# A change to a kernel

A Trainium2 kernel in raw Bass. Each change is traced through the code before it is run; then its result is given, and at the end why.

## The inputs

From the reference program:

~~~python
kernel_name = 'mk_vit_tower_d1_tok_img256_r4_ccaee5'
~~~

The reference program's inputs, by name, type and shape:

~~~text
x: float32 [4, 64, 56, 56]
L0_tok_w1: float32 [192, 64]
L0_tok_b1: float32 [192]
L0_tok_w2: float32 [64, 64]
L0_tok_b2: float32 [64]
L0_tok_pos_emb: float32 [7, 7]
L0_attn_Wq: float32 [64, 64]
L0_attn_Wk: float32 [64, 64]
L0_attn_Wv: float32 [64, 64]
L0_ffn_Wr: float32 [64, 8]
L0_ffn_br: float32 [8]
L0_ffn_W1: float32 [8, 64, 128]
L0_ffn_b1: float32 [8, 128]
L0_ffn_W2: float32 [8, 128, 64]
L0_ffn_b2: float32 [8, 64]
L0_ffn_gamma: float32 [64]
L0_ffn_beta: float32 [64]
~~~

## The kernel

This version passes the check below. Parts that the changes do not touch are left out, as marked.

~~~python
import math
import numpy as np
import concourse.bass as bass
from concourse import mybir
from contextlib import ExitStack
F32 = mybir.dt.float32
F16 = mybir.dt.float16
BF16 = mybir.dt.bfloat16
I32 = mybir.dt.int32
LOW = F16
ALU = mybir.AluOpType
ACT = mybir.ActivationFunctionType
AX = mybir.AxisListType
B, C, HT = 4, 64, 56
WS, NH = 4, 8
WT = WS * WS
NTOK = HT * HT
NW = HT // WS
NPAIR = NW * NW // 2
TILES = -(-NTOK // 128)
UT = 5
UPB = TILES // UT
UNITS = B * UPB
UP = UT * 4
UC = UP * WT
UTOK = UT * 128
HF = UTOK // 2
NE, NF = 8, 128
EPS = 1e-5
RW = HT + 2
RAWW = 6 + HT * RW + 2
KC = 448
NKC = NTOK // KC
CAPACITY = float(math.ceil(B * NTOK * 1.25 / NE))
HEAD_ROWS = 20
C_ID, C_REP, C_HEAD, C_PAR, C_WIN, C_EDGE = 0, 128, 384, 392, 408, 410
C_RANK = C_EDGE + TILES * WT
C_DIAG = C_RANK + NE
C_END = C_DIAG + B
# ... lines 40 to 67 left out
W_END = 722
def vit_tower(nc, x, wts, Wq, Wk, Wv, Wr, br, W1, b1_t, W2, fb2, gamma, beta, cst, out, tok):
    ctx = ExitStack()
    with ctx:
        def sb(name, shape, dt=F32):
            return ctx.enter_context(nc.sbuf_tensor(name, shape, dt))
        def sem(name):
            return ctx.enter_context(nc.semaphore(name))
        bank = [ctx.enter_context(nc.psum_tensor(f"bank{i}", [128, 512], F32)) for i in range(8)]
# ... lines 77 to 81 left out
        cs = sb("cs", [128, C_END])
# ... lines 83 to 96 left out
        def cut(n, dt=F32):
            words = n if dt in (F32, I32) else -(-n // 2)
            a = scr[:, at[0]:at[0] + words]
            at[0] += words
            assert at[0] <= 22300, at[0]
            return a if dt == F32 else a.bitcast(dt)
# ... lines 103 to 121 left out
        GROUP = 5
        NP = 2 * GROUP
        CLOSE = TILES + GROUP + 2
        TAIL = 2
        LEAD = 34
        JOBS = 3
# ... lines 128 to 157 left out
        b2s = cut(B * C).rearrange("p (b c) -> p b c", c=C)
        wq2, wk2, wv2 = (sb(n, [64, 128]) for n in ("wq2", "wk2", "wv2"))
        an = sb("an", [128, 128])
        a3 = sb("a3", [128, 3, 128], BF16)
        wvx = sb("wvx", [128, 66])
        sc = sb("sc", [128, 4])
        wr = sb("wr", [64, NE])
        brr = sb("brr", [B, NE])
        gar, ber = (sb(n, [128, C]) for n in ("gar", "ber"))
        ones = sb("ones", [128, 128])
        S = {n: sem(n) for n in (
            "consts_loaded",
            "win_weights_loaded",
            "glob_weights_loaded",
            "expert_weights_loaded",
            "band_ordered",
# ... lines 174 to 204 left out
            "tokens_transposed",
            "tokens_t_copied",
            "window_phase_done",
            "glob_weights_centred",
            "glob_products_ready",
            "product_max_ready",
            "product_part_ready",
            "job_computed",
            "job_used",
# ... lines 214 to 245 left out
        class Chain:
            def __init__(self, eng, name):
                self.eng, self.sem, self.n = eng, S[name], 0
            def __call__(self, ins, lag=0, meanwhile=None):
                self.n += 1
                ins.then_inc(self.sem, 1)
                if meanwhile:
                    meanwhile()
                if self.n > lag:
                    self.eng.wait_ge(self.sem, self.n - lag)
        def halves(ap):
            return ap.rearrange("p (n q) -> p n q", q=WT)
        def bc(ap, shape):
            return ap.to_broadcast(shape)
        def tk(ap, c=C):
            return ap.rearrange("p (t c) -> p t c", c=c)
        def unit_tiles(u):
            return slice(u * UT, u * UT + UT)
# ... lines 264 to 286 left out
        def band_rows(u):
            s_ = u % UPB
            return list(range(8 * UT * s_ // NW, min(NW, 8 * UT * (s_ + 1) // NW)))
        def band(b, a_):
            return (out[b].rearrange("(a i b j) c -> a b i (j c)", a=NW, i=WS, b=NW)[a_],
                    tok[b].rearrange("(n i j) c -> n i (j c)", i=WS, j=WS)[a_ * NW:(a_ + 1) * NW])
        def job_bank(idx):
            return bank[5 + idx % JOBS]
        SIDES = ((0, 2), (1, 3, 4))
        SIDE_AT = (0, 256)
        def hidden_at(i):
            side = next(z for z in range(2) if i in SIDES[z])
            return SIDE_AT[side] + 128 * SIDES[side].index(i)
        def chosen(n):
            return bank[7 if n == 1 else 1]
        @block.sync
        def _(sp):
            def load_x(b):
                head = HEAD_ROWS if b == 0 else 0
                image = []
                for hf in range(2):
                    off = 4 * (1 - hf)
                    image.append(raw[b % 2][64 * hf:64 * hf + 64, off:off + HT * RW].rearrange("p (r c) -> p r c", c=RW))
                    if head:
                        sp.dma_start(image[hf][:, 0:head, 0:HT], x[b, :, 2:2 + head, :]).then_inc(S["image_head_loaded"], 16)
                for hf, im in enumerate(image):
                    sp.dma_start(im[:, head:HT - 2, 0:HT], x[b, :, 2 + head:HT, :]).then_inc(S[f"image_loaded{b % 2}"], 16)
                    sp.dma_start(im[:, HT - 2:HT, 0:HT], x[b, :, 0:2, :]).then_inc(S[f"image_loaded{b % 2}"], 16)
            sp.dma_start(wt[:, :], wts).then_inc(S["win_weights_loaded"], 16)
            load_x(0)
            load_x(1)
            for d, s in ((wq2, Wq), (wk2, Wk), (wv2, Wv)):
                for hf in range(2):
                    sp.dma_start(d[:, 64 * hf:64 * hf + 64], s).then_inc(S["glob_weights_loaded"], 16)
            sp.dma_start(wr[:, :], Wr).then_inc(S["glob_weights_loaded"], 16)
            sp.dma_start(brr[:, :], br.to_broadcast([B, NE])).then_inc(S["glob_weights_loaded"], 16)
            sp.dma_start(gar[:, :], gamma.to_broadcast([128, C])).then_inc(S["glob_weights_loaded"], 16)
            sp.dma_start(ber[:, :], beta.to_broadcast([128, C])).then_inc(S["glob_weights_loaded"], 16)
            for b in range(2, B):
                sp.wait_ge(S["band_ordered"], NW * (b - 1))
# ... lines 327 to 333 left out
            def bands(u):
                sp.wait_ge(S[f"tokens_out{u % 2}"], 16 * (u // 2 + 1))
                for a_ in band_rows(u)[0::2 if u == UNITS - 1 else 1]:
                    dst, src = band(u // UPB, a_)
                    sp.dma_start(dst, src).then_inc(S["out_stored"], 16)
# ... lines 339 to 346 left out
        NW1 = 16
        NW2 = 16 * (6 + 4)
        @block.gpsimd
        def _(g):
# ... lines 351 to 362 left out
            def wrap(b, r0=0, r1=HT):
                if r1 < HT:
                    g.wait_ge(S["image_head_loaded"], 32)
                else:
                    g.wait_ge(S[f"image_loaded{b % 2}"], 64 * (b // 2 + 1))
                rows = raw[b % 2][64:128, 0:HT * RW].rearrange("p (r c) -> p r c", c=RW)
                ch(g.tensor_copy(rows[:, r0:r1, HT:HT + 2], rows[:, r0:r1, 0:2]))
            def order(b, wi):
                band = raw[b % 2][:, 6 + wi * WS * RW:6 + (wi + 1) * WS * RW].rearrange("p (i c) -> p i c", c=RW)
                src = band[:, :, 0:56].rearrange("p i (m q) -> p m i q", q=8)[:, :, :, 0:4]
                at0 = b * UPB * UC + wi * (NW // 2) * WT
                dst = xw[:, at0:at0 + (NW // 2) * WT].rearrange("p (m i q) -> p m i q", i=WS, q=WS)
                g.tensor_copy(dst, src).then_inc(S["band_ordered"], 1)
                g.wait_ge(S["band_ordered"], NW * b + wi + 1)
            def v_mask(u):
                g.wait_ge(S["repeated_copied"], u + 1)
                if u >= 2:
                    g.wait_ge(S["win_out_ready"], u - 1)
                for q in range(2):
                    r = slice(32 * q, 32 * q + 32)
                    g.tensor_tensor(vb[u % 2][r, :, 16 * q:16 * q + 16], rs[r, :].rearrange("p (n c) -> p n c", c=16),
                                    bc(cs[r, C_PAR:C_PAR + 16].rearrange("p (o c) -> p o c", o=1), [32, 48, 16]), ALU.mult).then_inc(S["values_placed_pool"], 1)
                    g.wait_ge(S["values_placed_pool"], 2 * u + q + 1)
            def s_shift(u):
                g.wait_ge(S["scores_max_ready"], 2 * u + 2)
                s = s1.rearrange("p (n k) -> p n k", k=WT)
                g.tensor_tensor(s, s, bc(mx.rearrange("p (n o) -> p n o", o=1), [128, UT * NH, WT]), ALU.subtract).then_inc(S["scores_shifted"], 1)
                g.wait_ge(S["scores_shifted"], u + 1)
            def p_norm(u):
                g.wait_ge(S["win_exp_ready"], 2 * u + 2)
                g.tensor_tensor(pn.rearrange("p (n k) -> p n k", k=WT), pn.rearrange("p (n k) -> p n k", k=WT),
                                bc(rden.rearrange("p (n o) -> p n o", o=1), [128, UT * NH, WT]), ALU.mult).then_inc(S["win_probs_ready"], 1)
                g.wait_ge(S["win_probs_ready"], u + 1)
            def root(n, stats):
                var, y = (stats[:, k * UT:(k + 1) * UT] for k in (3, 4))
                g.wait_ge(S["variance_ready"], n + 1)
                g.tensor_tensor(y, var, nhalf[:, :], ALU.pow).then_inc(S["root_ready"], 1)
            wrap(0, 0, HEAD_ROWS)
            for wi in range(NW):
                if wi == HEAD_ROWS // WS - 1:
                    wrap(0, HEAD_ROWS)
                order(0, wi)
                if wi == 5:
                    g.wait_ge(S["win_weights_loaded"], NW1)
                    g.tensor_tensor(bias[:, :, :], cs[:, C_EDGE:C_EDGE + TILES * WT].rearrange("p (t k) -> p t k", k=WT),
                                    bc(posq.rearrange("p (o k) -> p o k", o=1), [128, TILES, WT]), ALU.add).then_inc(S["setup_done"], 1)
                    g.wait_ge(S["setup_done"], 2)
            for u in range(UNITS + 3):
                if 1 <= u <= UNITS:
                    s_shift(u - 1)
                if u >= 3:
                    root(u - 3, ln_s[:, :])
                if 1 <= u <= UNITS:
                    p_norm(u - 1)
                if u < UNITS:
                    v_mask(u)
                    b, s_ = u // UPB + 1, u % UPB
                    if b < B:
                        if s_ == 0:
                            wrap(b)
                        for wi in range(3 * s_, min(NW, 3 * s_ + 3)):
                            order(b, wi)
            g.wait_ge(S["product_max_ready"], 1)
            g.partition_all_reduce(sc[:, 1:2], sc[:, 0:1], 128, bass.bass_isa.ReduceOp.max).then_inc(S["product_max_ready"], 1)
            def add_beta(i):
                g.wait_ge(S["expert_input_ready"], i + 1)
                hu = h[:, unit_tiles(i), :]
                ch(g.tensor_tensor(hu, hu, bc(ber[:, :].rearrange("p (o c) -> p o c", o=1), [128, UT, C]), ALU.add))
            g.wait_ge(S["glob_weights_loaded"], NW2)
            for i in range(UNITS - 2):
                root(UNITS + i, ln_s[:, :])
                add_beta(i)
            root(2 * UNITS - 2, ln_s[:, :])
            add_beta(UNITS - 2)
            root(2 * UNITS - 1, ln_s[:, :])
            add_beta(UNITS - 1)
            def out_rest(u):
                g.wait_ge(S["out_normed"], u + 1)
                y3 = tk(y2[u % 2])
                ch(g.tensor_tensor(y3, y3, bc(gar[:, :].rearrange("p (o c) -> p o c", o=1), [128, UT, C]), ALU.mult))
                if u >= 2:
                    g.wait_ge(S[f"tokens_out{u % 2}"], 16 * (u // 2))
                g.tensor_tensor(yo[u % 2], y3, h[:, unit_tiles(u), :], ALU.add).then_inc(S["out_ready"], 1)
                g.wait_ge(S["out_ready"], u + 1)
            def add_second_bias(u):
                g.wait_ge(S["expert_input_transposed"], u + 1)
                g.wait_ge(S["second_weights_ready"], 2 * (u // UPB) + 2)
                x3u = x3[:, unit_tiles(u), :]
                g.tensor_tensor(x3u, x3u, bc(b2s[:, u // UPB, :].rearrange("p (o c) -> p o c", o=1), [128, UT, C]), ALU.add).then_inc(S["residual_biased"], 1)
            add_second_bias(0)
            add_second_bias(1)
# ... lines 454 to 461 left out
        def _(a):
            ch = Chain(a, "scalar_chain")
            a.dma_start(cs[:, :], cst).then_inc(S["consts_loaded"], 16)
            a.wait_ge(S["win_weights_loaded"], NW1)
            a.wait_ge(S["consts_loaded"], 16)
            ch(a.activation(bqs[:, :], bqc, ACT.Copy, scale=float(1 / math.sqrt(C / NH))))
            def x_copy(u):
                b, s_ = u // UPB, u % UPB
                a.wait_ge(S["band_ordered"], NW * b + min(NW, -(-UP * (s_ + 1) // (NW // 2))))
                if u >= 2:
                    a.wait_ge(S["qkv_ready"], u - 1)
                a.activation(xu[u % 2][:, 0:UC], xw[:, u * UC:(u + 1) * UC], ACT.Copy).then_inc(S["x_copied"], 1)
            a.wait_ge(S["buffers_zeroed"], 1)
            x_copy(0)
            for u in range(UNITS + 4):
# ... lines 477 to 515 left out
                if u < UNITS:
# ... lines 517 to 519 left out
                    for q in range(2, 4):
                        r = slice(32 * q, 32 * q + 32)
                        for par in range(2):
                            c0 = 16 * q + 8 * par
                            a.activation(vb[u % 2][r, :, c0:c0 + 8], rs[r, :].rearrange("p (n c) -> p n c", c=16)[:, :, 8 * par:8 * par + 8], ACT.Copy,
                                         scale=cs[r, C_WIN + par:C_WIN + par + 1]).then_inc(S["values_placed_act"], 1)
                if 0 <= g < UNITS:
                    a.wait_ge(S["tokens_transposed"], g + 1)
                    a.activation(xt[:, g * UTOK:(g + 1) * UTOK], bank[2][:, :].bitcast(F16)[:, 0:UTOK], ACT.Copy).then_inc(S["tokens_t_copied"], 1)
                if u + 1 < UNITS:
                    x_copy(u + 1)
            a.wait_ge(S["product_part_ready"], 3)
            a.wait_ge(S["window_phase_done"], 1)
            def q_high(i, hf, idx):
                if i >= 3 and hf == 0:
                    a.wait_ge(S["energies_ready"], 2 * TILES * (i - 2))
                a.wait_ge(S["job_computed"], idx + 1)
                a.activation(qh[i % 3][:, HF * hf:HF * hf + HF], job_bank(idx)[:, 0:HF], ACT.Copy).then_inc(S["query_high"], 1)
            def unnorm(i):
                a.wait_ge(S["step_added"], (i + 1) * TILES)
                if i >= 1:
                    a.wait_ge(S["job_computed"], finish_job[i - 1] + 1)
                for hf in range(2):
                    r = slice(64 * hf, 64 * hf + 64)
                    a.activation(un[r, HF * hf:HF * hf + HF], bank[4][r, 0:HF], ACT.Copy).then_inc(S["sums_copied"], 1)
            for g in range(-LEAD, UNITS * TILES):
# ... lines 546 to 548 left out
                if g >= 0:
# ... lines 550 to 553 left out
                    for hf in range(2):
                        a.wait_ge(S["energies_ready"], 2 * g + hf + 1)
                        a.activation(p32[g % NP][:, HF * hf:HF * hf + HF], bank[(2 * g + hf) % 4][:, 0:HF], ACT.Exp, scale=sc[:, 1:2]).then_inc(S["exp_ready"], 1)
            unnorm(UNITS - 1)
            def pick_expert(n, e0, e1):
                for e in range(e0, e1):
                    m = n * NE + e
                    if m >= 2 * NE:
                        a.wait_ge(S["expert_added"], m - NE + 1)
                    a.activation(pick[e], ident, ACT.Copy, scale=cf[:, m:m + 1]).then_inc(S["diagonal_ready"], 1)
# ... lines 564 to 594 left out
        def _(t):
# ... lines 596 to 599 left out
            for u in range(UNITS + 4):
                e, f, d, g = u - 1, u - 2, u - 3, u - 4
                if 0 <= e < UNITS:
# ... lines 603 to 606 left out
                    for p in range(UP):
                        tt, q = p // 4, p % 4
                        l = t.matmul(bank[5 + tt // 4][32 * q:32 * q + 32, tt % 4 * 128:tt % 4 * 128 + 128],
                                     qb[e % 2][:, p, :], km[:, p, :, :], start=True, stop=True)
                    l.then_inc(S["win_scores_ready"], 1)
                if 0 <= d < UNITS:
# ... lines 613 to 620 left out
                    t.wait_ge(S["repeated_copied"], min(f + 2, UNITS))
                    for i in range(UT):
                        l = t.transpose(bank[3 + i // 4][:, i % 4 * 128:i % 4 * 128 + 128], pn[:, i * 128:i * 128 + 128], ident)
                    l.then_inc(S["probs_transposed"], 1)
                if u < UNITS:
                    t.wait_ge(S["x_copied"], u + 1)
                    if u >= 1:
                        t.wait_ge(S["queries_placed"], 2 * u)
                        t.wait_ge(S["keys_biased"], u)
                        t.wait_ge(S["values_biased"], u)
                    if u >= 3:
                        t.wait_ge(S["win_out_picked"], u - 2)
                    if u >= 5:
                        t.wait_ge(S["tokens_t_copied"], u - 4)
                    t.matmul(bank[0][:, 0:UC], wqb, xw[:, u * UC:(u + 1) * UC], start=True, stop=True)
                    t.matmul(bank[1][:, 0:UC], wkb, xw[:, u * UC:(u + 1) * UC], start=True, stop=True)
                    for j in range(3):
                        l = t.matmul(bank[2][:, 128 * j:128 * j + 128], xu[u % 2][:, 128 * j:128 * j + 128], wvb, start=True, stop=True)
                    l.then_inc(S["qkv_ready"], 1)
                if 0 <= d < UNITS:
                    t.wait_ge(S["win_out_t_copied"], d + 1)
                    for j in range(3):
                        l = t.matmul(bank[7][:, 128 * j:128 * j + 128], ots[:, 128 * j:128 * j + 128], w2b, start=True, stop=True)
                    l.then_inc(S["projection_ready"], 1)
                if u < UNITS:
                    t.wait_ge(S["values_biased"], u + 1)
                    if f >= 0:
                        t.wait_ge(S["probs_t_copied"], 2 * f + 2)
                    if u >= 1:
                        t.wait_ge(S["repeated_copied"], u)
                    for j in range(8):
                        for q in range(4):
                            l = t.matmul(bank[3 + j // 4][32 * q:32 * q + 32, j % 4 * 96:j % 4 * 96 + 96], cs[:, C_REP + 32 * j:C_REP + 32 * j + 32],
                                         v2.rearrange("p (n c) -> p n c", c=C)[:, :, 16 * q:16 * q + 16], start=True, stop=True)
                    l.then_inc(S["values_repeated"], 1)
                if 0 <= g < UNITS:
                    t.wait_ge(S["tokens_normed"], g + 1)
                    t.wait_ge(S["values_biased"], min(u + 1, UNITS))
                    if g >= 1:
                        t.wait_ge(S["tokens_t_copied"], g)
                    for i in range(UT):
                        l = t.transpose(bank[2][:, :].bitcast(F16)[:, i * 128:i * 128 + 128], xnu[:, i, :], id16[:, :])
                    l.then_inc(S["tokens_transposed"], 1)
                if 0 <= f < UNITS:
                    t.wait_ge(S["probs_t_copied"], 2 * f + 2)
                    t.wait_ge(S["values_placed_pool"], 2 * f + 2)
                    t.wait_ge(S["values_placed_act"], 4 * f + 4)
                    if u < UNITS:
                        t.wait_ge(S["queries_placed"], 2 * u + 2)
                        t.wait_ge(S["keys_biased"], u + 1)
                    if f >= 1:
                        t.wait_ge(S["win_out_picked"], f)
                    for p in range(UP):
                        tt, q = p // 4, p % 4
                        w0 = (3 * (p % 8) + p // 8) * 2
                        l = t.matmul(bank[tt // 4][32 * q:32 * q + 32, tt % 4 * 128:tt % 4 * 128 + 128],
                                     pts[:, tt * 128 + 32 * q:tt * 128 + 32 * q + 32], vb[f % 2][:, w0:w0 + 2, :], start=True, stop=True)
                    l.then_inc(S["win_out_ready"], 1)
            t.wait_ge(S["glob_weights_centred"], 3)
            t.wait_ge(S["tokens_t_copied"], UNITS)
            t.matmul(bank[2][:, 0:128], wq2[:, :], wk2[:, :], start=True, stop=True).then_inc(S["glob_products_ready"], 1)
            t.transpose(bank[3][:, 0:64], wv2[:, :], cs[0:64, C_ID:C_ID + 64]).then_inc(S["glob_products_ready"], 1)
            t.wait_ge(S["product_part_ready"], 3)
            t.wait_ge(S["window_phase_done"], 1)
            t.wait_ge(S["tokens_t_copied"], UNITS)
            def xslot(idx):
                if idx >= JOBS:
                    t.wait_ge(S["job_used"], idx - JOBS + 1)
                return job_bank(idx)
            def q_proj(i, hf, idx):
                bk_ = xslot(idx)
                c0 = i * UTOK + hf * HF
                for j in range(3):
                    l = t.matmul(bk_[:, 0:HF], a3[:, j, :], xt[:, c0:c0 + HF], start=j == 0, stop=j == 2)
                l.then_inc(S["job_computed"], 1)
            def q_max(i, n, idx):
                tt, kc = n // NKC, n % NKC
                bk_ = xslot(idx)
                c0 = i // UPB * TILES * 128 + kc * KC
                if n == 0:
                    t.wait_ge(S["query_high"], 2 * i + 2)
                t.matmul(bk_[:, 0:KC], qh[i % 3][:, tt * 128:tt * 128 + 128], xt[:, c0:c0 + KC], start=True, stop=True).then_inc(S["job_computed"], 1)
            def max_rows(i, hf, idx):
                t.wait_ge(S["maxima_ready"], i + 1)
                bk_ = xslot(idx)
                for c0 in (0, 128, 256):
                    lo = hf * HF + c0
                    n = min(128, HF - c0)
                    while n > 0:
                        tt, p0 = lo // 128, lo % 128
                        m = min(n, 128 - p0)
                        l = t.matmul(bk_[0:64, lo - hf * HF:lo - hf * HF + m], zm[:, tt, :], id16[:, p0:p0 + m], start=True, stop=True)
                        lo += m
                        n -= m
                l.then_inc(S["job_computed"], 1)
            def finish(i, _, idx):
                t.wait_ge(S["sums_copied"], 2 * i + 2)
                bk_ = xslot(idx)
                for j in range(UT):
                    l = t.matmul(bk_[:, 66 * j:66 * j + 66], un[:, 128 * j:128 * j + 128], wvx[:, :], start=True, stop=True)
                l.then_inc(S["job_computed"], 1)
            def energies(i, k):
                s = i * TILES + k
                if k == 0:
                    t.wait_ge(S["job_used"], shift_job[i] + 2)
                kt = i // UPB * TILES + k
                for hf in range(2):
                    n = 2 * s + hf
                    if n >= 4:
                        t.wait_ge(S["exp_ready"], n - 3)
                    for j, q in enumerate((qh, ql)):
                        l = t.matmul(bank[n % 4][:, 0:HF], xt[:, kt * 128:kt * 128 + 128], q[i % 3][:, HF * hf:HF * hf + HF], start=j == 0, stop=j == 1)
                    l.then_inc(S["energies_ready"], 1)
            def values(s):
                i, k = s // TILES, s % TILES
                kt = i // UPB * TILES + k
                if k == 0 and i >= 1:
                    t.wait_ge(S["sums_copied"], 2 * i)
                t.wait_ge(S["exp_ready"], 2 * s + 2)
                for hf in range(2):
                    l = t.matmul(bank[4][64 * hf:64 * hf + 64, 0:HF], xv[:, kt, :], p32[s % NP][:, HF * hf:HF * hf + HF], start=k == 0, stop=k == TILES - 1)
                l.then_inc(S["step_added"], 1)
# ... lines 743 to 752 left out
            def keep_warm(bk_, n):
                for _ in range(n):
                    t.matmul(bk_[:, 0:HF], xt[:, 0:128], xt[:, 0:HF], start=True, stop=True)
            t.wait_ge(S["exp_ready"], 2 * UNITS * TILES)
            t.wait_ge(S["expert_input_ready"], UNITS - 1)
            for b in range(B - 1):
                t.matmul(bank[4][0:64, 384 + b:385 + b], acc3[:, b, :], ones[:, 0:1], start=True, stop=True)
            for i in range(TILES):
                if i == TILES - UT:
# ... lines 762 to 765 left out
            t.wait_ge(S["router_step_vector"], 1)
            t.matmul(bank[6][0:B, 16:16 + NE], acc3t[0:64, :], wr[:, :], start=True, stop=True).then_inc(S["router_step_tensor"], 1)
            keep_warm(bank[2], 8)
            t.wait_ge(S["router_step_vector"], 2)
            t.matmul(bank[6][0:B, 32:32 + NE], ones[0:B, 0:B], rt[0:B, 0:NE], start=True, stop=True).then_inc(S["router_step_tensor"], 1)
            keep_warm(bank[2], 36)
            t.wait_ge(S["router_step_vector"], 3)
            t.matmul(bank[6][:, 64:64 + 4 * B * NE], ones[0:B, :], cf[0:B, :], start=True, stop=True).then_inc(S["router_step_tensor"], 1)
            def select(n, e0, e1):
                if n >= 2 and e0 == 0:
                    t.wait_ge(S["second_weights_ready"], n)
                for e in range(e0, e1):
                    if n == 1:
                        t.wait_ge(S["diagonal_ready_vector"], e + 1)
                    else:
                        t.wait_ge(S["diagonal_ready"], (n * NE if n == 0 else (n - 1) * NE) + e + 1)
                    t.matmul(chosen(n)[:, 0:NF + 2 * C], (pick1 if n == 1 else pick)[e], wd[:, e, :], start=e == 0, stop=e == NE - 1)\
                        .then_inc(S["expert_added"], 1)
            def second(u):
                if u >= 2:
                    t.wait_ge(S["expert_out_read"], u - 1)
                if u % UPB == 0:
                    t.wait_ge(S["second_weights_ready"], 2 * (u // UPB) + 2)
                t.wait_ge(S["hidden_ready"], 4 * u + 4)
                for i in range(UT):
                    for k in range(2):
                        l = t.matmul(bank[6 + u % 2][:, C * i:C * i + C], hs[u % 2][k][:, hidden_at(i):hidden_at(i) + 128],
                                     w2s[:, 2 * (u // UPB) + k, :], start=k == 0, stop=k == 1)
                l.then_inc(S["expert_out_ready"], 1)
            def turn(u):
                if u >= 1:
                    t.wait_ge(S["expert_input_t_copied"], u)
                for j, i in enumerate((0, 2, 3)):
                    pair = x3[:, u * UT + i:u * UT + i + 2, :].rearrange("p t c -> p (t c)")
                    l = t.transpose(bank[0][:, 128 * j:128 * j + 128], pair, ident)
                l.then_inc(S["expert_input_transposed"], 1)
# ... lines 802 to 805 left out
            for u in range(UNITS):
# ... lines 807 to 811 left out
                for k in range(2):
                    for side in range(2):
# ... lines 814 to 816 left out
                        r, w = slice(64 * side, 64 * side + 64), 128 * len(SIDES[side])
                        t.matmul(bank[2 + n][:, 0:w], w1s[r, 2 * (u // UPB) + k, :], xt3[u % 2][r, 0:w], start=True, stop=True).then_inc(S["hidden_sums_ready"], 1)
                r = u % UPB
                if u // UPB + 1 < B and r >= 1:
# ... lines 821 to 827 left out
        def _(v_):
            v = v_
            ch = Chain(v, "vector_chain")
            NORM = 6
            def norm_stage(n, j, src, dst, masked, signal=None, meanwhile=None):
                s, m, q, var, y = (ln_s[:, k * UT:(k + 1) * UT] for k in range(5))
                c3, q3 = tk(ln_c[:, :]), tk(ln_q[:, :])
                if j == 0:
                    ch(v.tensor_reduce(s, src, AX.X, ALU.add), 0, meanwhile)
                    ch(v.tensor_scalar(m, s, 1.0 / C, None, ALU.mult), 0, meanwhile)
                elif j == 1:
                    ch(v.tensor_tensor(c3, src, bc(m.rearrange("p (t o) -> p t o", o=1), [128, UT, C]), ALU.subtract), 0, meanwhile)
                elif j == 2:
                    ch(v.tensor_tensor(q3, c3, c3, ALU.mult), 0, meanwhile)
                elif j == 3:
                    ch(v.tensor_reduce(q, q3, AX.X, ALU.add), 0, meanwhile)
                elif j == 4:
                    v.tensor_scalar(var, q, 1.0 / C, EPS, ALU.mult, ALU.add).then_inc(S["variance_ready"], 1)
                else:
                    v.wait_ge(S["root_ready"], n + 1)
                    if masked:
                        ch(v.tensor_tensor(y, y, valid[:, :], ALU.mult))
                    n = dst.shape[-1]
                    l = v.tensor_tensor(dst, c3[:, :, 0:n], bc(y.rearrange("p (t o) -> p t o", o=1), [128, UT, n]), ALU.mult)
                    if signal is None:
                        ch(l)
                    else:
                        l.then_inc(signal, 1)
            def split(src, dst, n):
                ch(v.tensor_copy(dst[:, :, 0:n], src[:, :, 0:n]))
                return v.tensor_tensor(dst[:, :, C:C + n], src[:, :, 0:n], dst[:, :, 0:n], ALU.subtract)
            ch(v.memset(o, 0.0))
            for x_ in xu:
                ch(v.memset(x_, 0.0))
            ch(v.memset(xnu[:, :, :], 1.0))
            for b_ in qb:
                ch(v.memset(b_, 0.0))
            ch(v.memset(vb[0], 0.0))
            v.memset(vb[1], 0.0).then_inc(S["buffers_zeroed"], 1)
            v.wait_ge(S["consts_loaded"], 16)
            v.wait_ge(S["win_weights_loaded"], NW1)
            for u in range(UNITS + 3):
                e, w, d = u - 1, u - 2, u - 3
                if 0 <= e < UNITS:
                    v.wait_ge(S["win_scores_ready"], e + 1)
                    if e >= 1:
                        v.wait_ge(S["win_exp_ready"], 2 * e)
                    if e == 0:
                        v.wait_ge(S["setup_done"], 2)
                    t0 = e % UPB * UT
                    for i, n in ((0, 4), (1, 1)):
                        dst = s1[:, 512 * i:512 * i + 128 * n].rearrange("p (t h k) -> p t h k", h=NH, k=WT)
                        src = bank[5 + i][:, 0:128 * n].rearrange("p (t h k) -> p t h k", h=NH, k=WT)
                        bb = bc(bias[:, t0 + 4 * i:t0 + 4 * i + n, :].rearrange("p t (o k) -> p t o k", o=1), [128, n, NH, WT])
                        l = v.tensor_tensor(dst, src, bb, ALU.add)
                        if i == 0:
                            ch(l, 1)
                            score_part = ch.n
                        else:
                            l.then_inc(S["scores_max_ready"], 1)
                if u < UNITS:
                    v.wait_ge(S["qkv_ready"], u + 1)
                    if u >= 1:
                        v.wait_ge(S["values_repeated"], u)
                    v.tensor_tensor(v2.rearrange("p (n c) -> p n c", c=128), bank[2][:, 0:384].rearrange("p (n c) -> p n c", c=128),
                                    bc(bvr.rearrange("p (o c) -> p o c", o=1), [128, 3, 128]), ALU.add).then_inc(S["values_biased"], 1)
                if 0 <= e < UNITS:
                    v.wait_ge(S["vector_chain"], score_part)
                    v.wait_ge(S["scores_max_ready"], 2 * e + 1)
                    v.tensor_reduce(mx, s1.rearrange("p (n k) -> p n k", k=WT), AX.X, ALU.max).then_inc(S["scores_max_ready"], 1)
                heads = list(range(NH)) if u < UNITS else []
                def next_key():
                    if heads:
                        hh = heads.pop(0)
                        v.tensor_scalar(km[:, :, hh, :], halves(kk), cs[:, C_HEAD + hh:C_HEAD + hh + 1], None, ALU.mult).then_inc(S["key_head_masked"], 1)
                if d >= 0:
                    v.wait_ge(S["projection_ready"], d + 1)
                    hu = h[:, unit_tiles(d), :]
                    l = v.tensor_tensor(hu, bank[7][:, 0:UT * C].rearrange("p (t c) -> p t c", c=C),
                                        bc(b2r.rearrange("p (o c) -> p o c", o=1), [128, UT, C]), ALU.add)
                    l.then_inc(S["residual_ready"], 1)
                    v.wait_ge(S["residual_ready"], d + 1)
                    if d >= 1:
                        v.wait_ge(S["tokens_normed"], d)
                if u < UNITS:
                    v.wait_ge(S["keys_biased"], u + 1)
                if d >= 0:
                    xvu = xv[:, unit_tiles(d), 0:63]
                    for j in range(NORM - 1):
                        norm_stage(d, j, hu, None, False, None, next_key)
                while heads:
                    next_key()
                if 0 <= e < UNITS:
                    v.wait_ge(S["win_exp_ready"], 2 * e + 1)
                    if e >= 1:
                        v.wait_ge(S["win_probs_ready"], e)
                    ch(v.tensor_reduce(den, pn.rearrange("p (n k) -> p n k", k=WT), AX.X, ALU.add), 1)
                    den_done = ch.n
                o3 = o.rearrange("p (t c) -> p t c", c=C)
                pair = [bank[i][:, 0:128 * n].rearrange("p (t w c) -> p t w c", w=2, c=C) for i, n in ((0, 4), (1, 1))]
                if 0 <= w < UNITS:
# ... lines 929 to 931 left out
                    for i, n in ((0, 4), (1, 1)):
                        ch(v.tensor_scalar(o3[:, 4 * i:4 * i + n, :], pair[i][:, :, 0, :], cs[:, C_WIN:C_WIN + 1], None, ALU.mult), 1)
                    o_done = ch.n
                if 0 <= e < UNITS:
                    v.wait_ge(S["vector_chain"], den_done)
                    v.reciprocal(rden, den).then_inc(S["win_exp_ready"], 1)
                if 0 <= w < UNITS:
                    for i, n in ((0, 4), (1, 1)):
                        v.wait_ge(S["vector_chain"], o_done - 1 + i)
                        l = v.scalar_tensor_tensor(o3[:, 4 * i:4 * i + n, :], pair[i][:, :, 1, :], cs[:, C_WIN + 1:C_WIN + 2], o3[:, 4 * i:4 * i + n, :],
                                                   ALU.mult, ALU.add)
                        if i == 0:
                            ch(l, 1)
                        else:
                            v.wait_ge(S["vector_chain"], ch.n)
                            l.then_inc(S["win_out_picked"], 1)
                if d >= 0:
                    norm_stage(d, NORM - 1, hu, xvu, d % UPB == UPB - 1)
                    if d >= 1:
                        v.wait_ge(S["tokens_transposed"], d)
                    if d % UPB == UPB - 1:
                        ch(v.tensor_copy(xnu[:, :, 63:64], valid[:, :].rearrange("p (t o) -> p t o", o=1)))
                    elif d % UPB == 0 and d:
                        ch(v.tensor_copy(xnu[:, :, 63:64], ones[:, 0:UT].rearrange("p (t o) -> p t o", o=1)))
                    split(xvu, xnu, 63).then_inc(S["tokens_normed"], 1)
            v.wait_ge(S["glob_weights_loaded"], NW2)
            for wgt in (wq2, wk2, wv2):
                for hf in (1, 0):
                    l = v.tensor_scalar(wgt[:, 64 * hf:64 * hf + 64], wgt[:, 64 * hf:64 * hf + 64], wgt[:, 63:64], None, ALU.subtract)
                    if hf:
                        ch(l)
                l.then_inc(S["glob_weights_centred"], 1)
            v.wait_ge(S["glob_products_ready"], 2)
            ch(v.tensor_copy(wvx[:, 0:64], bank[3][:, 0:64]))
            ch(v.tensor_tensor(wvx[:, 64:66], cs[:, C_ID + 63:C_ID + 65], cs[:, C_ID + 127:C_ID + 129], ALU.add))
            ch(v.tensor_copy(an[:, :], bank[2][:, 0:128]))
            v.tensor_reduce(sc[:, 0:1], an[:, :], AX.X, ALU.max, apply_absolute_value=True).then_inc(S["product_max_ready"], 1)
            v.wait_ge(S["product_max_ready"], 2)
            ch(v.tensor_scalar(sc[:, 1:2], sc[:, 1:2], 1e-30, None, ALU.max))
            ch(v.reciprocal(sc[:, 2:3], sc[:, 1:2]))
            ch(v.tensor_scalar(an[:, :], an[:, :], sc[:, 2:3], None, ALU.mult))
            for j in range(3):
                v.tensor_copy(a3[:, j, :], an[:, :]).then_inc(S["product_part_ready"], 1)
                if j < 2:
                    v.wait_ge(S["product_part_ready"], j + 1)
                    ch(v.tensor_tensor(an[:, :], an[:, :], a3[:, j, :], ALU.subtract))
            v.wait_ge(S["tokens_t_copied"], UNITS)
            v.wait_ge(S["win_out_ready"], UNITS)
            ch(v.memset(un, 0.0))
            v.memset(zm, 0.0).then_inc(S["window_phase_done"], 1)
            v.wait_ge(S["window_phase_done"], 1)
            def q_low(i, hf, idx):
                v.wait_ge(S["query_high"], 2 * i + hf + 1)
                c = slice(HF * hf, HF * hf + HF)
                v.tensor_tensor(ql[i % 3][:, c], job_bank(idx)[:, 0:HF], qh[i % 3][:, c], ALU.subtract).then_inc(S["job_used"], 1)
            def k_max(i, n, idx):
                v.wait_ge(S["job_computed"], idx + 1)
                if n == 0 and i >= 2:
                    v.wait_ge(S["maxima_ready"], i - 1)
                v.tensor_reduce(mxk[i % 2][:, n // NKC, n % NKC:n % NKC + 1], job_bank(idx)[:, 0:KC], AX.X, ALU.max).then_inc(S["job_used"], 1)
            def q_shift(i, n, idx):
                v.wait_ge(S["job_computed"], idx + 1)
                c = slice(HF * n, HF * n + HF)
                v.tensor_tensor(qh[i % 3][32:64, c], job_bank(idx)[32:64, 0:HF], qh[i % 3][32:64, c], ALU.add).then_inc(S["job_used"], 1)
            def top(i):
                v.wait_ge(S["job_used"], maxima_jobs[i])
                if i >= 1:
                    v.wait_ge(S["job_computed"], shift_job[i - 1] + 2)
                ch(v.tensor_reduce(mq, mxk[i % 2], AX.X, ALU.max))
                v.tensor_scalar(zm[:, :, 63:64], mq.rearrange("p (t o) -> p t o", o=1), -1.0, None, ALU.mult).then_inc(S["maxima_ready"], 1)
            def close(i, idx):
                v.wait_ge(S["job_computed"], idx + 1)
                pr = job_bank(idx)[:, 0:66 * UT].rearrange("p (t c) -> p t c", c=66)
                a3_ = tk(att)
                ch(v.reciprocal(rd.rearrange("p (t o) -> p t o", o=1), pr[:, :, 64:65]))
                ch(v.tensor_scalar(rd, rd, float(C) ** -0.5, None, ALU.mult))
                l = v.tensor_tensor(a3_, pr[:, :, 0:C], bc(rd.rearrange("p (t o) -> p t o", o=1), [128, UT, C]), ALU.mult)
                l.then_inc(S["job_used"], 1)
                v.wait_ge(S["job_used"], idx + 1)
                hu = h[:, unit_tiles(i), :]
                ch(v.tensor_tensor(hu, hu, a3_, ALU.add))
            def close_norm(i, j):
                norm_stage(UNITS + i, j, h[:, unit_tiles(i), :], x3[:, unit_tiles(i), :], i % UPB == UPB - 1, S["expert_input_ready"])
            for g in range(-LEAD, UNITS * TILES + TAIL):
                for kind, i, n, idx in jobs.get(g, ()):
                    if kind == "F":
                        close(i, idx)
                    elif kind == "T":
                        q_shift(i, n, idx)
                    elif kind == "Q":
                        q_low(i, n, idx)
                    else:
# ... lines 1024 to 1031 left out
                if j == NORM + 6 and i % UPB == UPB - 1 and 0 <= i < UNITS - 1:
                    b = i // UPB
                    v.wait_ge(S["expert_input_ready"], i + 1)
                    ch(v.tensor_reduce(acc3[:, b, :], x3[:, b * TILES:(b + 1) * TILES, :].rearrange("p t c -> p c t"), AX.X, ALU.add))
            close(UNITS - 1, finish_job[UNITS - 1])
            for j in range(NORM):
                close_norm(UNITS - 1, j)
            v.wait_ge(S["router_step_tensor"], 1)
            v.tensor_scalar(acc3t[0:64, :], bank[4][0:64, 384:384 + B], 1.0 / NTOK, None, ALU.mult).then_inc(S["router_step_vector"], 1)
            v.wait_ge(S["router_step_tensor"], 2)
            R = lambda j, n=NE: rt[0:B, 8 * j:8 * j + n]
            ch(v.tensor_tensor(R(1), bank[6][0:B, 16:16 + NE], brr[:, :], ALU.add))
            def softmax(src, dst, k):
                ch(v.tensor_reduce(R(2, 1), src, AX.X, ALU.max))
                v.tensor_scalar(R(3), src, R(2, 1), None, ALU.subtract).then_inc(S["logits_shifted"], 1)
                v.wait_ge(S["router_exp_ready"], k)
                ch(v.tensor_reduce(R(5, 1), R(4), AX.X, ALU.add))
                ch(v.reciprocal(R(6, 1), R(5, 1)))
                return v.tensor_scalar(dst, R(4), R(6, 1), None, ALU.mult)
            softmax(R(1), R(0), 1).then_inc(S["router_step_vector"], 1)
            v.wait_ge(S["router_step_tensor"], 3)
            ch(v.reciprocal(R(7), bank[6][0:B, 32:32 + NE]))
            ch(v.tensor_scalar(R(9), R(7), CAPACITY / NTOK, 1.0, ALU.mult, ALU.min))
            ch(v.tensor_tensor(R(9), R(9), R(0), ALU.mult))
            ch(softmax(R(9), R(1), 2))
            rank = cs[0:B, C_RANK:C_RANK + NE]
            ch(v.max(R(10), R(1)))
            for k in range(2):
                hot = R(12 + k)
                ch(v.scalar_tensor_tensor(R(14), R(1), R(10)[:, k:k + 1], rank, ALU.is_equal, ALU.mult))
                ch(v.tensor_reduce(R(15, 1), R(14), AX.X, ALU.max))
                ch(v.tensor_scalar(hot, rank, R(15, 1), None, ALU.is_equal))
                if k == 0:
                    ch(v.scalar_tensor_tensor(R(1), hot, -2.0, R(1), ALU.mult, ALU.add))
            v.tensor_scalar(R(17, 2), R(10)[:, 0:2], R(10)[:, 0:1], None, ALU.subtract).then_inc(S["logits_shifted"], 1)
            v.wait_ge(S["router_exp_ready"], 3)
            ch(v.tensor_reduce(R(5, 1), R(18, 2), AX.X, ALU.add))
            ch(v.reciprocal(R(6, 1), R(5, 1)))
            ch(v.tensor_scalar(R(19, 2), R(18, 2), R(6, 1), None, ALU.mult))
            hot2 = rt[0:B, 8 * 12:8 * 14]
            gated = rt[0:B, 8 * 14:8 * 16]
            ch(v.tensor_tensor(gated.rearrange("p (k e) -> p k e", k=2), hot2.rearrange("p (k e) -> p k e", k=2),
                               bc(R(19, 2).rearrange("p (k o) -> p k o", o=1), [B, 2, NE]), ALU.mult))
            cf4 = cf[0:B, :].rearrange("p (z b n) -> p z b n", z=2, b=B)
            diag = bc(cs[0:B, C_DIAG:C_DIAG + B].rearrange("p (b o) -> p b o", o=1), [B, B, 2 * NE])
            for z, part in enumerate((hot2, gated)):
                l = v.tensor_tensor(cf4[:, z], bc(part.rearrange("p (o n) -> p o n", o=1), [B, B, 2 * NE]), diag, ALU.mult)
# ... lines 1079 to 1087 left out
            for e in range(NE):
                v.tensor_scalar(pick1[e], ident, cf[:, NE + e:NE + e + 1], None, ALU.mult).then_inc(S["diagonal_ready_vector"], 1)
            v.wait_ge(S["expert_weights_loaded"], 16 * 5)
            ch(v.tensor_reduce(gate, cz[:, 1], AX.X, ALU.add), 1)
            picked = w2f.rearrange("p (n e) -> p n e", e=NE)
            ch(v.tensor_tensor(picked, cz[:, 0], bc(b1d.rearrange("p (o e) -> p o e", o=1), [128, 2 * B, NE]), ALU.mult))
            ch(v.tensor_reduce(b1s, picked, AX.X, ALU.add))
            def choose(n):
                v.wait_ge(S["expert_added"], NE * n + NE)
                b2_ = b2s[:, n // 2, :]
                w1p, w2p, b2p, gt = chosen(n)[:, 0:128], chosen(n)[:, 128:192], chosen(n)[:, 192:256], gate[:, n:n + 1]
                v.tensor_copy(w1s[:, n, :], w1p).then_inc(S["first_weights_ready"], 1)
                if n % 2 == 0:
                    ch(v.tensor_scalar(b2_, b2p, gt, None, ALU.mult))
                else:
                    ch(v.scalar_tensor_tensor(b2_, b2p, gt, b2_, ALU.mult, ALU.add))
                v.wait_ge(S["first_weights_ready"], n + 1)
                v.tensor_scalar(w2s[:, n, :], w2p, gt, None, ALU.mult).then_inc(S["second_weights_ready"], 1)
            choose(0)
            choose(1)
            def norm_tail(u):
                y = ln_s3[u % 2][:, 4 * UT:5 * UT]
                v.wait_ge(S["root_ready"], 2 * UNITS + u + 1)
                if u >= 2:
                    v.wait_ge(S["out_ready"], u - 1)
                v.tensor_tensor(tk(y2[u % 2]), tk(ln_c3[u % 2]), bc(y.rearrange("p (t o) -> p t o", o=1), [128, UT, C]), ALU.mult)\
                    .then_inc(S["out_normed"], 1)
            for u in range(UNITS):
# ... lines 1116 to 1120 left out
                y3 = tk(y1)
                l = v.tensor_tensor(y3, bank[6 + u % 2][:, 0:UT * C].rearrange("p (t c) -> p t c", c=C), x3[:, unit_tiles(u), :], ALU.add)
                l.then_inc(S["expert_out_read"], 1)
                v.wait_ge(S["expert_out_read"], u + 1)
                s, m, q, var = (ln_s3[u % 2][:, k * UT:(k + 1) * UT] for k in range(4))
                c3, q3 = tk(ln_c3[u % 2]), tk(ln_q[:, :])
                ch(v.tensor_reduce(s, y3, AX.X, ALU.add))
                ch(v.tensor_scalar(m, s, 1.0 / C, None, ALU.mult))
                ch(v.tensor_tensor(c3, y3, bc(m.rearrange("p (t o) -> p t o", o=1), [128, UT, C]), ALU.subtract))
                ch(v.tensor_tensor(q3, c3, c3, ALU.mult))
                if u >= 1:
                    norm_tail(u - 1)
                ch(v.tensor_reduce(q, q3, AX.X, ALU.add))
                v.tensor_scalar(var, q, 1.0 / C, EPS, ALU.mult, ALU.add).then_inc(S["variance_ready"], 1)
            norm_tail(UNITS - 1)
_W = ["x", "wts", "Wq", "Wk", "Wv", "Wr", "br", "W1", "b1_t", "W2", "fb2", "gamma", "beta", "cst"]
def kernel(**i):
# ... lines 1138 to 1144 left out
    for hf in range(2):
# ... lines 1146 to 1160 left out
    for name in _W:
        arrays[f"in_{name}"] = np.ascontiguousarray(given[name])
        args.append(nc.dram_tensor(f"in_{name}", arrays[f"in_{name}"].shape, mybir.dt.from_np(arrays[f"in_{name}"].dtype), kind="ExternalInput").ap())
    args.append(nc.dram_tensor("out", (B, NTOK, C), F32, kind="ExternalOutput").ap())
    args.append(nc.dram_tensor("tokens", (B, TILES * 128, C), F32, kind="Internal").ap())
# ... lines 1166 to 1169 left out
~~~

## The check

Each version is built for the chip and then run in the instruction-level simulator with its race detector on. The run must end, and the outputs must be finite and agree with the reference within bounds. A version can fail by a data race, a semaphore race, a deadlock, NaN or inf, wrong values, a read of memory that it has not written, or a refusal by the build. The simulator fills memory that was never written with NaN and refuses most reads of bytes that still belong to an earlier tile.

## Change 1, to the kernel above

~~~diff
--- before.py
+++ after.py
@@ -422,8 +422,9 @@
                             wrap(b)
                         for wi in range(3 * s_, min(NW, 3 * s_ + 3)):
                             order(b, wi)
-            g.wait_ge(S["product_max_ready"], 1)
-            g.partition_all_reduce(sc[:, 1:2], sc[:, 0:1], 128, bass.bass_isa.ReduceOp.max).then_inc(S["product_max_ready"], 1)
+                if u == 6:
+                    g.wait_ge(S["product_max_ready"], 1)
+                    g.partition_all_reduce(sc[:, 1:2], sc[:, 0:1], 128, bass.bass_isa.ReduceOp.max).then_inc(S["product_max_ready"], 1)
             def add_beta(i):
                 g.wait_ge(S["expert_input_ready"], i + 1)
                 hu = h[:, unit_tiles(i), :]
@@ -676,10 +677,10 @@
                         l = t.matmul(bank[tt // 4][32 * q:32 * q + 32, tt % 4 * 128:tt % 4 * 128 + 128],
                                      pts[:, tt * 128 + 32 * q:tt * 128 + 32 * q + 32], vb[f % 2][:, w0:w0 + 2, :], start=True, stop=True)
                     l.then_inc(S["win_out_ready"], 1)
-            t.wait_ge(S["glob_weights_centred"], 3)
-            t.wait_ge(S["tokens_t_copied"], UNITS)
-            t.matmul(bank[2][:, 0:128], wq2[:, :], wk2[:, :], start=True, stop=True).then_inc(S["glob_products_ready"], 1)
-            t.transpose(bank[3][:, 0:64], wv2[:, :], cs[0:64, C_ID:C_ID + 64]).then_inc(S["glob_products_ready"], 1)
+                if u == 4:
+                    t.wait_ge(S["glob_weights_centred"], 3)
+                    t.matmul(bank[1][:, 384:512], wq2[:, :], wk2[:, :], start=True, stop=True).then_inc(S["glob_products_ready"], 1)
+                    t.transpose(bank[1][:, 320:384], wv2[:, :], cs[0:64, C_ID:C_ID + 64]).then_inc(S["glob_products_ready"], 1)
             t.wait_ge(S["product_part_ready"], 3)
             t.wait_ge(S["window_phase_done"], 1)
             t.wait_ge(S["tokens_t_copied"], UNITS)
@@ -856,6 +857,30 @@
             def split(src, dst, n):
                 ch(v.tensor_copy(dst[:, :, 0:n], src[:, :, 0:n]))
                 return v.tensor_tensor(dst[:, :, C:C + n], src[:, :, 0:n], dst[:, :, 0:n], ALU.subtract)
+            def centre_weights():
+                v.wait_ge(S["glob_weights_loaded"], NW2)
+                for wgt in (wq2, wk2, wv2):
+                    for hf in (1, 0):
+                        l = v.tensor_scalar(wgt[:, 64 * hf:64 * hf + 64], wgt[:, 64 * hf:64 * hf + 64], wgt[:, 63:64], None, ALU.subtract)
+                        if hf:
+                            ch(l)
+                    l.then_inc(S["glob_weights_centred"], 1)
+            def product_max():
+                v.wait_ge(S["glob_products_ready"], 2)
+                ch(v.tensor_copy(wvx[:, 0:64], bank[1][:, 320:384]))
+                ch(v.tensor_tensor(wvx[:, 64:66], cs[:, C_ID + 63:C_ID + 65], cs[:, C_ID + 127:C_ID + 129], ALU.add))
+                ch(v.tensor_copy(an[:, :], bank[1][:, 384:512]))
+                v.tensor_reduce(sc[:, 0:1], an[:, :], AX.X, ALU.max, apply_absolute_value=True).then_inc(S["product_max_ready"], 1)
+            def product_parts():
+                v.wait_ge(S["product_max_ready"], 2)
+                ch(v.tensor_scalar(sc[:, 1:2], sc[:, 1:2], 1e-30, None, ALU.max))
+                ch(v.reciprocal(sc[:, 2:3], sc[:, 1:2]))
+                ch(v.tensor_scalar(an[:, :], an[:, :], sc[:, 2:3], None, ALU.mult))
+                for j in range(3):
+                    v.tensor_copy(a3[:, j, :], an[:, :]).then_inc(S["product_part_ready"], 1)
+                    if j < 2:
+                        v.wait_ge(S["product_part_ready"], j + 1)
+                        ch(v.tensor_tensor(an[:, :], an[:, :], a3[:, j, :], ALU.subtract))
             ch(v.memset(o, 0.0))
             for x_ in xu:
                 ch(v.memset(x_, 0.0))
@@ -954,27 +979,12 @@
                     elif d % UPB == 0 and d:
                         ch(v.tensor_copy(xnu[:, :, 63:64], ones[:, 0:UT].rearrange("p (t o) -> p t o", o=1)))
                     split(xvu, xnu, 63).then_inc(S["tokens_normed"], 1)
-            v.wait_ge(S["glob_weights_loaded"], NW2)
-            for wgt in (wq2, wk2, wv2):
-                for hf in (1, 0):
-                    l = v.tensor_scalar(wgt[:, 64 * hf:64 * hf + 64], wgt[:, 64 * hf:64 * hf + 64], wgt[:, 63:64], None, ALU.subtract)
-                    if hf:
-                        ch(l)
-                l.then_inc(S["glob_weights_centred"], 1)
-            v.wait_ge(S["glob_products_ready"], 2)
-            ch(v.tensor_copy(wvx[:, 0:64], bank[3][:, 0:64]))
-            ch(v.tensor_tensor(wvx[:, 64:66], cs[:, C_ID + 63:C_ID + 65], cs[:, C_ID + 127:C_ID + 129], ALU.add))
-            ch(v.tensor_copy(an[:, :], bank[2][:, 0:128]))
-            v.tensor_reduce(sc[:, 0:1], an[:, :], AX.X, ALU.max, apply_absolute_value=True).then_inc(S["product_max_ready"], 1)
-            v.wait_ge(S["product_max_ready"], 2)
-            ch(v.tensor_scalar(sc[:, 1:2], sc[:, 1:2], 1e-30, None, ALU.max))
-            ch(v.reciprocal(sc[:, 2:3], sc[:, 1:2]))
-            ch(v.tensor_scalar(an[:, :], an[:, :], sc[:, 2:3], None, ALU.mult))
-            for j in range(3):
-                v.tensor_copy(a3[:, j, :], an[:, :]).then_inc(S["product_part_ready"], 1)
-                if j < 2:
-                    v.wait_ge(S["product_part_ready"], j + 1)
-                    ch(v.tensor_tensor(an[:, :], an[:, :], a3[:, j, :], ALU.subtract))
+                if u == 3:
+                    centre_weights()
+                elif u == 5:
+                    product_max()
+                elif u == 7:
+                    product_parts()
             v.wait_ge(S["tokens_t_copied"], UNITS)
             v.wait_ge(S["win_out_ready"], UNITS)
             ch(v.memset(un, 0.0))
~~~

### Trace

1. Hunks in diff order, with UPB = 25/5 = 5, UNITS = 20, UC = 320.
 - Pool: the wait on `product_max_ready` and the `partition_all_reduce` on `sc` move from after the unit loop into the end of u = 6.
 - Tensor: the product matmul and the `wv2` transpose move into the end of u = 4. Their targets change from bank[2] 0:128 and bank[3] 0:64 to bank[1] 384:512 and 320:384. One wait on `tokens_t_copied` goes.
 - Vector: three helpers are defined. `wq2/wk2/wv2`, `wvx`, `an`, `sc`, `a3` and bank[1] 320:512 are touched.
 - Vector: the straight block is removed, and the helpers are called at the end of u = 3, 5 and 7.

2. Pool. Does the wait at u = 6 stop a cycle member? `g.wait_ge(S["product_max_ready"], 1)` needs Vector's `product_max()` at the end of u = 5. Vector's u = 5 needs `root_ready` 3 (d = 2), which comes from Pool's `root(2)` at Pool u = 5, `win_exp_ready` 9, behind Pool's `s_shift(4)` at u = 5, and `win_probs_ready` 4, which Pool raises at u = 4. All of these precede Pool's stop at the end of u = 6. The second increment comes from the reduce, which follows its own wait for 1, so the values 1 and 2 are ordered. Vector's u = 7 wait for 2 needs only Pool's u = 6. The Pool reduce touches `sc`, an SBUF tensor of its own, so the Pool rule about PSUM is not met. This part closes.

3. Tensor, deadlock. At the end of u = 4, `t.wait_ge(S["glob_weights_centred"], 3)` needs Vector's end of u = 3. That in turn needs `glob_weights_loaded` 160, from ten DMAs of 16 that `sp` issues straight after `load_x(1)`, with no printed wait before them. Vector's u = 3 asks Tensor for `qkv_ready` 4, scores for e = 2, `win_out_ready` for w = 1 and projection for d = 0, all in Tensor iterations up to u = 3. Vector's u = 5 wait for `glob_products_ready` 2 asks for Tensor's end of u = 4. No cycle forms on the printed lines.

4. Tensor, bytes. Does the new target overlap live data in bank[1]? Keys write `bank[1][:, 0:UC]`, columns 0:320. Window outputs for tt = 4 write bank[1] 0:128. Columns 320:384 and 384:512 are not written by the printed window-phase lines. A `start=True` clears has_written bits over the bank, but each matmul here is a group of one (`start=True, stop=True`), so no partial sum is lost. The transposed output is [128, 64] fp32 from a [64, 128] operand, and 384:512 is 128 columns inside one bank. The bytes and shapes are sound.

5. Tensor, the bank. Columns are disjoint, but the Trainium skill's page on PSUM says that two different engines must not access one bank and quadrant at the same time, even at different columns, and that guarding must be by bank. What orders the new writes against Vector's reads of bank[1]?
 At u = 4, f = 2, Tensor first waits `keys_biased` 5, so the key reads of bank[1] are over. It also waits `win_out_picked` 2. It then writes the window outputs for unit 2 into bank[0] and bank[1] 0:128, and the last matmul does `l.then_inc(S["win_out_ready"], 1)`, giving 3. The next Tensor instructions are the wait on `glob_weights_centred` 3, met since Vector's end of u = 3, and then the matmul into bank[1].
 Vector at u = 4, w = 2 picks unit 2. The lines 929 to 931 are left out, but the data makes this pick depend on `win_out_ready` 3. Its reads are `pair[1]` = bank[1] 0:128, twice: once in `tensor_scalar`, once in `scalar_tensor_tensor`. The end of that pick is `win_out_picked` 3, and Tensor does not wait for 3 before the product matmul. Its first printed wait for 3 is `t.wait_ge(S["win_out_picked"], u - 2)` at u = 5.
 So the same increment that releases Vector's reads of bank[1] also precedes Tensor's new writes to bank[1] on all four quadrants, with nothing between them. The accesses are unordered.

6. Vector, the read side. Does anything keep Tensor out of bank[1] while `product_max()` copies 320:384 and 384:512? Vector runs it at the end of u = 5, after the pick of w = 3, which raises `win_out_picked` to 4. Tensor at u = 6 waits `win_out_picked` 4, `queries_placed` 12, `keys_biased` 6 and `values_biased` 6, then writes `bank[1][:, 0:UC]`. All of these can be met before Vector reaches `product_max()`: `values_biased` 6 is raised early in Vector's u = 5. The scores for e = 5 need key masks, also before the end of u = 5. The probability transposes for f = 4 need `win_exp_ready` 10, raised by `v.reciprocal(rden, den)` in u = 5, still earlier. None of the printed waits names the end of `product_max()`. A second unordered pair on bank[1] exists, a Tensor write against two Vector reads.

7. For comparison, the old targets: the products were written to bank[2] and bank[3] only after the loop, behind `tokens_t_copied` 20, and no later Tensor write came before `product_part_ready` 3. Both orderings went with the move.

8. Vector, remaining places. `centre_weights` subtracts column 63 with hf = 1 first, then hf = 0, as before, and `ch(l)` orders the pair. `an`, `a3`, `wvx`, `sc` are separate `sb` tensors, so no `scr` aliasing arises at their earlier use. `product_parts` at u = 7 reads `sc[:, 1:2]` after value 2. ACT waits `product_part_ready` 3 after its loop, a value reached earlier now.

9. Removed waits before `memset(un)`: Vector previously waited for Pool's reduce, hence the end of Pool's loop. Now `win_out_ready` 20 and `tokens_t_copied` 20 stand. The latter needs the last tokens, whose norm needed Pool's `root(19)`, the last of Pool's loop work, so Pool's loop has ended. That closes.

10. Weighing: no deadlock, no operand fault and no byte overlap. The fault met first is bank[1] at u = 4: Tensor's product matmul against Vector's pick of unit 2. The second is at u = 5/6. Both are conflicts by bank and not by byte, so the forecast rests on the check counting bank conflicts, which the PSUM rule supports. The forecast is a race over PSUM bank 1.

Verdict before the run: it fails with a data race (chance of passing: 27 in 100).

### Result

The version failed with a data race.

~~~text
PsumBankConflict: PSUM bank conflict (core 0): DVE READ(bank1) and the earlier PE WRITE(bank1) both use PSUM bank 1, partitions 0-31, and nothing orders them: the earlier instruction is PE instruction #359 and engine DVE is only synchronized with PE instructions through #357.
Prior Instruction I-5074 :  PE Matmult out=[dt.float32@bank1_set+320:[[512, 128], [1, 64]]] in=[dt.float32@cs_set:[[822, 64], [1, 64]], dt.float32@wv2_set:[[128, 64], [1, 128]]] start_tensor_calc=True stop_tensor_calc=True is_transpose=True tile_size=(64, 128) tile_position=(0, 0)  update:S[glob_products_ready]++1
Current Instruction I-14447 : DVE TensorScalarPtr wait:S[vector_chain]>=36 out=[dt.float32@scr_set+21032:[[22300, 128], [1, 64]]] in=[dt.float32@bank1_set:[[512, 128], [1, 64]], dt.float32@cs_set+408:[[822, 128], [1, 1]]] op0=AluOpType.mult reverse0=False op1=AluOpType.bypass reverse1=False apply_transpose=False is_tensor_scalar_addr=False is_scalar_tensor_tensor=False is_tensor_tensor_scan=False negate_second_output=False  update:S[vector_chain]++1
~~~

## Trying a fix

Step 5 found this fault: PE #359 is the `wv2` transpose at bank1+320, and I-14447 is Vector's first bank[1] read of that pick. A wait for `win_out_picked` 3 is missing before both new writes. Step 6's second pair needs `product_max_ready` 1 before Tensor's u = 6 keys.

~~~diff
--- before.py
+++ after.py
@@ -634,4 +634,6 @@
                     if u >= 5:
                         t.wait_ge(S["tokens_t_copied"], u - 4)
+                    if u == 6:
+                        t.wait_ge(S["product_max_ready"], 1)
                     t.matmul(bank[0][:, 0:UC], wqb, xw[:, u * UC:(u + 1) * UC], start=True, stop=True)
                     t.matmul(bank[1][:, 0:UC], wkb, xw[:, u * UC:(u + 1) * UC], start=True, stop=True)
@@ -680,4 +682,5 @@
                 if u == 4:
                     t.wait_ge(S["glob_weights_centred"], 3)
+                    t.wait_ge(S["win_out_picked"], 3)
                     t.matmul(bank[1][:, 384:512], wq2[:, :], wk2[:, :], start=True, stop=True).then_inc(S["glob_products_ready"], 1)
                     t.transpose(bank[1][:, 320:384], wv2[:, :], cs[0:64, C_ID:C_ID + 64]).then_inc(S["glob_products_ready"], 1)
~~~

`win_out_picked` 3 follows both bank[1] reads of unit 2, and `product_max_ready` 1 follows both bank copies, so each Tensor write is ordered. On printed lines Vector reaches either increment using only Tensor work already issued. Pool's second increment follows the counted first, so that count does not race. Left-out ACT waits could still close a cycle, and an unseen reader or reused buffer may surface; both look less likely than a pass. Chance of passing: 85 in 100.

The patched version passed the check.

The run confirms that with both waits the race detector reports nothing; the patched version was not run on a chip. The first wait cures the reported fault. The second was never tested alone, so its need rests on the code. Tensor gives up overlap with Vector's pick and with `product_max()`. Another place for the products is Tensor's u = 5, just after the existing `win_out_picked` 3 wait; that was not run, and the wait at u = 6 would still be needed for the second pair.

## Why change 1 failed

The deciding rule, in the message and in the Trainium skill's PSUM page, is by bank and quadrant. Before the change, `glob_weights_centred` was raised after Vector's whole loop, so the product writes followed every pick, and they went to banks 2 and 3. On a chip the PSUM page says overlapping accesses raise `PSUM_COLLISION` and readers mostly get wrong data, disjoint columns included; no overlap on a chip was run.

The trace in hindsight. Step 5 decided it, and the recount gives the same values. Step 10 ranks "Tensor's product matmul against Vector's pick of unit 2" first; the message names the transpose, #359, and with synchronization only through #357 the matmul before it is equally unordered. Step 5 leaned on left-out lines for the pick's wait, and the message's #357 fits that dependence. Step 6's second pair rests partly on left-out waits and was not run to a report; the patched version orders it as well, so no run shows whether it would have been reported.

To carry over. When a matmul or transpose is moved into spare columns of a PSUM bank inside a pipelined loop, list every other engine's access to that bank, at any column, in the 32-partition quadrants that the new write touches, and check that each one is ordered against the new write. An increment issued before the new write does not cover it.
